# A change to a kernel

A Trainium2 kernel in Tile for eight cores. Each change is traced through the code before it is run; then its result is given, and at the end why.

## The inputs

From the reference program:

~~~python
kernel_name = 'mk_prb_d1_jaxref_r8_314585'
~~~

The reference program's inputs, by name, type and shape, before any split over the cores:

~~~text
L0_attn_x: bfloat16 [4, 1024, 256]
L0_attn_W_kvd: bfloat16 [256, 64]
L0_attn_b_kvd: bfloat16 [64]
L0_attn_W_ku: bfloat16 [64, 2048]
L0_attn_b_ku: bfloat16 [2048]
L0_attn_W_vu: bfloat16 [64, 2048]
L0_attn_b_vu: bfloat16 [2048]
L0_attn_W_kr: bfloat16 [64, 1024]
L0_attn_b_kr: bfloat16 [1024]
L0_attn_W_qd: bfloat16 [256, 192]
L0_attn_b_qd: bfloat16 [192]
L0_attn_W_qu: bfloat16 [192, 2048]
L0_attn_b_qu: bfloat16 [2048]
L0_attn_W_qr: bfloat16 [192, 1024]
L0_attn_b_qr: bfloat16 [1024]
L0_attn_W_o: bfloat16 [2048, 256]
L0_attn_b_o: bfloat16 [256]
L0_ffn_weight: bfloat16 [256, 256]
L0_ffn_bias: bfloat16 [256]
~~~

## The kernel

This version passes the check below. Lines that stand in the diff are not repeated here, as marked.

~~~python
import numpy as np
import concourse.bass as bass
import concourse.tile as tile
from concourse import mybir
F32 = mybir.dt.float32
F16 = mybir.dt.float16
BF = mybir.dt.bfloat16
I32 = mybir.dt.int32
ACT = mybir.ActivationFunctionType
ALU = mybir.AluOpType
AX = mybir.AxisListType
PSUM = bass.MemoryType.PSUM
ALL = [list(range(8))]
def input_shard_spec():
    hb = "hbm"
    return {
        "L0_attn_x": (("core_a", "core_b"), None, None),
        "L0_attn_W_ku": (None, hb),
        "L0_attn_b_ku": (hb,),
        "L0_attn_W_vu": (None, hb),
        "L0_attn_b_vu": (hb,),
        "L0_attn_W_kr": (None, hb),
        "L0_attn_b_kr": (hb,),
        "L0_attn_W_qu": (None, hb),
        "L0_attn_b_qu": (hb,),
        "L0_attn_W_qr": (None, hb),
        "L0_attn_b_qr": (hb,),
        "L0_attn_W_o": (hb, None),
    }
def _tables():
    inv = 1.0 / 10000.0 ** (np.arange(0, 64, 2) / 64.0)
    ang = inv[:, None] * np.arange(1024)[None, :]
    c, s = np.cos(ang), np.sin(ang)
    cos = np.concatenate([c, c, c, c], 0).astype(np.float16)
    sin = np.concatenate([-s, s, -s, s], 0).astype(np.float16)
    return np.stack([cos, sin], 1)
def kernel(tc, ins, outs):
    nc = tc.nc
# ... lines 39 to 224 stand in the diff
            bsum = cst.tile([128, 256], F32, name="bsum")
            G_.tensor_add(bsum[:], bo[:, 0, :], bo[:, 1, :])
# ... lines 227 to 340 stand in the diff
~~~

## The check

Each version is built for the chip and then run in the instruction-level simulator with its race detector on. The run must end, and the outputs must be finite and agree with the reference within bounds. A version can fail by a data race, a semaphore race, a deadlock, NaN or inf, wrong values, a read of memory that it has not written, or a refusal by the build. The simulator fills memory that was never written with NaN and refuses most reads of bytes that still belong to an earlier tile. Tile gives a tile its slot at its first write; tiles of one tag take their slots in the order in which the code first writes them, while other ready work may be reordered; a deadlock over slots is found when the kernel is built.

## Change 1, to the kernel above

~~~diff
--- before.py
+++ after.py
@@ -39,186 +39,186 @@
     g = lambda n: ins["L0_attn_" + n]
     out = outs[0]
     sc = float(1.0 / np.sqrt(192.0))
+    ET = mybir.EngineType
     tabs_d = nc.inline_tensor(_tables(), name="ropetab")
-    id16_d = nc.inline_tensor(np.eye(128, dtype=np.float16), name="id16")
+    eye = np.eye(128, dtype=np.float16)
+    idp_d = nc.inline_tensor(np.stack([eye, eye[np.arange(128) ^ 32]], 1), name="idp")
     with (
         tc.tile_pool(name="cst", bufs=1) as cst,
         tc.tile_pool(name="wrk", bufs=2) as wrk,
         tc.tile_pool(name="pp", bufs=3) as pp,
         tc.tile_pool(name="psS", bufs=2, space=PSUM) as psS,
         tc.tile_pool(name="psT", bufs=2, space=PSUM) as psT,
-        tc.tile_pool(name="psC", bufs=2, space=PSUM) as psC,
+        tc.tile_pool(name="psM", bufs=1, space=PSUM) as psM,
+        tc.tile_pool(name="psC", bufs=1, space=PSUM) as psC,
     ):
         S_, A_, V_, G_, T_ = nc.sync, nc.scalar, nc.vector, nc.gpsimd, nc.tensor
-        A_.preload_act_table(ACT.Exp)
         xr = g("x")[0].rearrange("(t p) c -> p t c", p=128)
         xt = [cst.tile([128, 4, 256], BF, name=f"xt{h}") for h in range(2)]
-        S_.dma_start(xt[0][:], xr[:, 0:4, :])
-        id16 = cst.tile([128, 128], F16, name="id16t")
-        A_.dma_start(id16[:], id16_d[:, :])
+        idp = cst.tile([128, 2, 128], F16, name="idpt")
         wcat = cst.tile([128, 2, 256], BF, name="wcat")
-        S_.dma_start(wcat[:, :, 0:192], g("W_qd").rearrange("(k p) c -> p k c", p=128))
-        S_.dma_start(wcat[:, :, 192:256], g("W_kvd").rearrange("(k p) c -> p k c", p=128))
         wkv = cst.tile([128, 1024], BF, name="wkv")
-        A_.dma_start(wkv[0:64, :], g("W_ku")[:, :])
-        A_.dma_start(wkv[64:128, :], g("W_vu")[:, :])
         wqua = cst.tile([128, 1024], BF, name="wqua")
         wqub = cst.tile([64, 1024], BF, name="wqub")
-        A_.dma_start(wqua[:], g("W_qu")[0:128, :])
-        A_.dma_start(wqub[:], g("W_qu")[128:192, :])
         brow = cst.tile([26, 128], BF, name="brow")
-        G_.dma_start(brow[16:17, :], g("b_qd")[0:128].rearrange("(t p) -> t p", t=1))
-        G_.dma_start(brow[17:18, 0:64], g("b_qd")[128:192].rearrange("(t p) -> t p", t=1))
-        G_.dma_start(brow[17:18, 64:128], g("b_kvd").rearrange("(t p) -> t p", t=1))
-        G_.dma_start(brow[0:8, :], g("b_qu").rearrange("(t p) -> t p", p=128))
-        G_.dma_start(brow[8:12, :], g("b_qr").rearrange("(t p) -> t p", p=128))
-        G_.dma_start(brow[12:16, :], g("b_kr").rearrange("(t p) -> t p", p=128))
-        G_.dma_start(brow[18:26, :], g("b_vu").rearrange("(t p) -> t p", p=128))
         wq1 = cst.tile([128, 512], BF, name="wq1")
         wq2 = cst.tile([128, 512], BF, name="wq2")
         wkr = cst.tile([128, 512], BF, name="wkr")
-        a1 = cst.tile([128, 4, 2, 64], F16, name="a1")
-        a2 = cst.tile([128, 4, 2, 64], F16, name="a2")
-        V_.memset(wq2[64:128, :].bitcast(F32), 0.0)
-        V_.memset(wkr[0:64, :].bitcast(F32), 0.0)
-        V_.memset(a2[64:128].rearrange("p a b c -> p (a b c)").bitcast(F32), 0.0)
+        tabs = cst.tile([128, 2, 1024], F16, name="tabs")
+        wo = cst.tile([128, 8, 256], BF, name="wo")
+        wf = cst.tile([128, 2, 256], BF, name="wf")
+        bo = cst.tile([128, 2, 256], BF, name="bo")
+        row = lambda ap, p=128: ap.rearrange("(t p) -> t p", p=p)
+        S_.dma_start(xt[0][:], xr[:, 0:4, :])
+        A_.dma_start(idp[:], idp_d[:, :, :])
+        A_.dma_start(wqua[:], g("W_qu")[0:128, :])
+        A_.dma_start(wkv[0:64, :], g("W_ku")[:, :])
+        A_.dma_start(wkv[64:128, :], g("W_vu")[:, :])
+        A_.dma_start(wqub[:], g("W_qu")[128:192, :])
+        S_.dma_start(wcat[:, :, 0:192], g("W_qd").rearrange("(k p) c -> p k c", p=128))
+        S_.dma_start(wcat[:, :, 192:256], g("W_kvd").rearrange("(k p) c -> p k c", p=128))
+        G_.dma_start(brow[16:17, :], row(g("b_qd")[0:128]))
+        G_.dma_start(brow[17:18, 0:64], row(g("b_qd")[128:192], 64))
+        G_.dma_start(brow[17:18, 64:128], row(g("b_kvd"), 64))
+        G_.dma_start(brow[0:8, :], row(g("b_qu")))
+        G_.dma_start(brow[8:12, :], row(g("b_qr")))
+        G_.dma_start(brow[12:16, :], row(g("b_kr")))
+        S_.dma_start(brow[18:26, :], row(g("b_vu")))
         S_.dma_start(wkr[64:128, :], g("W_kr")[:, :])
         S_.dma_start(wq1[:], g("W_qr")[0:128, :])
         S_.dma_start(wq2[0:64, :], g("W_qr")[128:192, :])
-        tabs = cst.tile([128, 2, 1024], F16, name="tabs")
         S_.dma_start(tabs[:, :, 0:512], tabs_d[:, :, 0:512])
         S_.dma_start(xt[1][:], xr[:, 4:8, :])
         S_.dma_start(tabs[:, :, 512:1024], tabs_d[:, :, 512:1024])
-        wo = cst.tile([128, 8, 256], BF, name="wo")
-        G_.dma_start(wo[:], g("W_o").rearrange("(h d) c -> d h c", d=128))
-        wf = cst.tile([128, 2, 256], BF, name="wf")
-        G_.dma_start(wf[:], ins["L0_ffn_weight"].rearrange("(t p) c -> p t c", p=128))
-        bo = cst.tile([128, 2, 256], BF, name="bo")
-        G_.dma_start(bo[:, 0, :], g("b_o")[:].partition_broadcast(128))
-        G_.dma_start(bo[:, 1, :], ins["L0_ffn_bias"][:].partition_broadcast(128))
+        A_.preload_act_table(ACT.Exp)
+        id16 = idp[:, 0, :]
+        perm = idp[:, 1, :]
         idb = cst.tile([128, 128], BF, name="idb")
-        V_.tensor_copy(idb[:], id16[:])
         cmask = cst.tile([128, 128], BF, name="cmask")
-        V_.memset(cmask[:], 0.0)
-        G_.affine_select(cmask[:], cmask[:], pattern=[[-1, 128]], compare_op=ALU.is_ge,
-                         fill=-1.0e9, base=0, channel_multiplier=1)
         mhalf = cst.tile([128, 4], F32, name="mhalf")
-        V_.memset(mhalf[:], -0.5)
+        a1 = cst.tile([128, 4, 2, 64], F16, name="a1")
+        a2 = cst.tile([128, 4, 2, 64], F16, name="a2")
         xnT = [cst.tile([128, 2, 512], F16, name=f"xnT{h}") for h in range(2)]
         m0 = [cst.tile([128, 512], F16, name=f"m0_{h}") for h in range(2)]
         m1 = [cst.tile([128, 512], F16, name=f"m1_{h}") for h in range(2)]
-        KQ = [cst.tile([128, 2, 8, 512], F16, name=f"KQ{h}") for h in range(2)]
+        KQ = [cst.tile([128, 8, 2, 512], F16, name=f"KQ{h}") for h in range(2)]
         Vt = [cst.tile([128, 4, 65], F16, name=f"Vt{h}") for h in range(2)]
-        for h in range(2):
-            V_.memset(Vt[h][:, :, 64:65], 1.0)
         bT = cst.tile([128, 26], F32, name="bT")
         bTh = cst.tile([128, 26], BF, name="bTh")
         bqr = cst.tile([128, 4], F32, name="bqr")
-        p = psC.tile([128, 26], BF, name="ctx")
-        T_.transpose(p[:], brow[:], idb[0:26, 0:26])
-        V_.tensor_copy(bT[:], p[:])
-        V_.tensor_copy(bTh[:], bT[:])
-        V_.tensor_scalar_mul(bqr[:], bT[:, 8:12], sc)
-        def ln(h):
-            st = wrk.tile([128, 4, 6], F32, name="st")
-            mv = wrk.tile([128, 4, 2], F32, name="mv")
-            for t in range(4):
-                V_.bn_stats(st[:, t, :], xt[h][:, t, :])
-            for t in range(4):
-                V_.bn_aggr(mv[:, t, :], st[:, t, :])
-            ve = wrk.tile([128, 4], F32, name="ve")
-            rs = wrk.tile([128, 4], F32, name="rs")
-            V_.tensor_scalar_add(ve[:], mv[:, :, 1], 1e-5)
-            G_.tensor_tensor(rs[:], ve[:], mhalf[:], op=ALU.pow)
-            xn = wrk.tile([128, 4, 256], F16, name="xn")
-            for t in range(4):
-                V_.tensor_scalar(xn[:, t, :], xt[h][:, t, :], mv[:, t, 0:1], rs[:, t:t + 1],
-                                 op0=ALU.subtract, op1=ALU.mult)
-            return xn
-        def proj(h, xn):
-            px = psT.tile([128, 2, 512], F16, name="T")
-            for t in range(4):
-                for k in range(2):
-                    T_.transpose(px[:, k, t * 128:(t + 1) * 128], xn[:, t, k * 128:(k + 1) * 128], id16[:])
-            V_.tensor_copy(xnT[h][:], px[:])
-            pq = psS.tile([128, 2, 512], F32, name="S")
-            for m in (1, 0):
-                for k in range(2):
-                    T_.matmul(pq[:, m, :], wcat[:, k, m * 128:(m + 1) * 128], xnT[h][:, k, :],
-                              start=(k == 0), stop=(k == 1))
-            V_.tensor_scalar_add(m1[h][:], pq[:, 1, :], bT[:, 17:18])
-            A_.activation(m0[h][:], pq[:, 0, :], ACT.Identity, bias=bT[:, 16:17])
-            KTv = KQ[h][:, 0].rearrange("p (t e) s -> p t e s", e=2)
-            src = m1[h][64:128, :].unsqueeze(1).broadcast_to([64, 4, 512])
-            S_.dma_start(KTv[64:128, :, 0, :], src)
-            S_.dma_start(KTv[0:64, :, 1, :], src)
-            pv = psC.tile([128, 4, 128], F16, name="ctx")
-            for b in range(4):
-                T_.transpose(pv[:, b, :], m1[h][:, b * 128:(b + 1) * 128], id16[:])
-            V_.tensor_copy(Vt[h][:, :, 0:64], pv[:, :, 64:128])
-        def prep_pair(h, t):
-            cs = slice(t * 128, (t + 1) * 128)
-            hs = slice(h * 512, (h + 1) * 512)
-            ps = psS.tile([128, 2, 512], F32, name="S")
-            T_.matmul(ps[:, 0, :], wkr[:, cs], m1[h][:], start=True, stop=True)
-            T_.matmul(ps[:, 1, :], wq1[:, cs], m0[h][:], start=True, stop=False)
-            T_.matmul(ps[:, 1, :], wq2[:, cs], m1[h][:], start=False, stop=True)
-            r = wrk.tile([128, 2, 512], F16, name="raw", bufs=3)
-            w = wrk.tile([128, 2, 512], F16, name="sw", bufs=3)
-            A_.activation(r[:, 0, :], ps[:, 0, :], ACT.Identity, bias=bT[:, 12 + t:13 + t])
-            A_.activation(r[:, 1, :], ps[:, 1, :], ACT.Identity, bias=bqr[:, t:t + 1], scale=sc)
-            for a, b in ((0, 32), (32, 0), (64, 96), (96, 64)):
-                S_.dma_start(w[a:a + 32], r[b:b + 32])
-            pl = psT.tile([128, 512], F32, name="T")
-            T_.matmul(pl[:], a1v[:, t], m0[h][:], start=True, stop=False)
-            T_.matmul(pl[:], a2v[:, t], m1[h][:], start=False, stop=True)
-            tmp = wrk.tile([128, 512], F16, name="lat")
-            A_.activation(tmp[:], pl[:], ACT.Identity, bias=lb[:, t:t + 1], scale=sc)
-            S_.dma_start(KQ[h][0:64, 1, 2 * t + 1, :], tmp[0:64])
-            S_.dma_start(KQ[h][64:128, 1, 2 * t, :], tmp[64:128])
-            cosb = tabs[:, 0, hs].unsqueeze(1).broadcast_to([128, 2, 512])
-            sinb = tabs[:, 1, hs].unsqueeze(1).broadcast_to([128, 2, 512])
-            (V_ if h == 0 else G_).tensor_mul(r[:], r[:], cosb)
-            V_.tensor_mul(w[:], w[:], sinb)
-            V_.tensor_add(KQ[h][0:64, :, 2 * t, :], r[0:64], w[0:64])
-            (V_ if h == 0 else G_).tensor_add(KQ[h][64:128, :, 2 * t + 1, :], r[64:128], w[64:128])
         wkvT = cst.tile([128, 8, 128], BF, name="wkvT")
         wquTa = cst.tile([128, 8, 128], BF, name="wquTa")
         wquTb = cst.tile([128, 8, 64], BF, name="wquTb")
         lb = cst.tile([128, 4], F32, name="lb")
-        for src, dst, n in ((wkv, wkvT, 128), (wqua, wquTa, 128), (wqub, wquTb, 64)):
-            p = psT.tile([128, 8, n], BF, name="T")
-            for h in range(8):
-                T_.transpose(p[:, h, :], src[:, h * 128:(h + 1) * 128], idb[0:n, 0:n])
-            A_.copy(dst[:], p[:])
-        xn0 = ln(0)
-        proj(0, xn0)
-        pa = psS.tile([128, 2, 4, 2, 64], F32, name="S")
-        pl = psC.tile([128, 4], F32, name="ctx")
-        for h in range(8):
-            T_.matmul(pa[:, 0, h // 2, 1 - h % 2, :], wquTa[:, h, :], wkvT[:, h, 0:64], start=True, stop=True)
-        for h in range(8):
-            T_.matmul(pa[0:64, 1, h // 2, 1 - h % 2, :], wquTb[:, h, :], wkvT[:, h, 0:64], start=True, stop=True)
-        for h in range(8):
-            e = 1 - h % 2
-            T_.matmul(pl[e * 64:(e + 1) * 64, h // 2:h // 2 + 1], wkvT[:, h, 0:64], bTh[:, h:h + 1],
-                      start=True, stop=True)
-        A_.copy(a1[:], pa[:, 0])
-        A_.copy(a2[0:64], pa[0:64, 1])
-        V_.tensor_scalar_mul(lb[:], pl[:], sc)
-        a1v = a1[:].rearrange("p t e k -> p t (e k)")
-        a2v = a2[:].rearrange("p t e k -> p t (e k)")
         Mt = cst.tile([128, 4, 256], F16, name="Mt")
         bwT = cst.tile([128, 2, 256], F16, name="bwT")
         bias2 = cst.tile([128, 256], F32, name="bias2")
         xb = [cst.tile([128, 4, 256], F32, name=f"xb{h}") for h in range(2)]
-        def out_weights():
-            pm = psS.tile([128, 4, 256], F32, name="S")
-            for h in range(8):
-                t, e = h // 2, h % 2
+        a1v = a1[:].rearrange("p t e k -> p t (e k)")
+        a2v = a2[:].rearrange("p t e k -> p t (e k)")
+        V_.memset(mhalf[:], -0.5)
+        V_.memset(wq2[64:128, :].bitcast(F32), 0.0)
+        V_.memset(wkr[0:64, :].bitcast(F32), 0.0)
+        V_.memset(a2[64:128].rearrange("p a b c -> p (a b c)").bitcast(F32), 0.0)
+        V_.memset(cmask[:], 0.0)
+        for h in range(2):
+            V_.memset(Vt[h][:, :, 64:65], 1.0)
+        class LN:
+            def __init__(s, h):
+                s.h = h
+            def stats(s):
+                st = wrk.tile([128, 4, 6], F32, name="st")
+                s.mv = wrk.tile([128, 4, 2], F32, name="mv")
+                for t in range(4):
+                    V_.bn_stats(st[:, t, :], xt[s.h][:, t, :])
+                for t in range(4):
+                    V_.bn_aggr(s.mv[:, t, :], st[:, t, :])
+                ve = wrk.tile([128, 4], F32, name="ve")
+                s.rs = wrk.tile([128, 4], F32, name="rs")
+                V_.tensor_scalar_add(ve[:], s.mv[:, :, 1], 1e-5)
+                G_.tensor_tensor(s.rs[:], ve[:], mhalf[:], op=ALU.pow)
+            def scale(s):
+                s.xn = wrk.tile([128, 4, 256], F16, name="xn")
+                for t in range(4):
+                    V_.tensor_scalar(s.xn[:, t, :], xt[s.h][:, t, :], s.mv[:, t, 0:1], s.rs[:, t:t + 1],
+                                     op0=ALU.subtract, op1=ALU.mult)
+            def tr(s):
+                px = psT.tile([128, 2, 512], F16, name="T")
+                for t in range(4):
+                    for k in range(2):
+                        T_.transpose(px[:, k, t * 128:(t + 1) * 128], s.xn[:, t, k * 128:(k + 1) * 128], id16)
+                V_.tensor_copy(xnT[s.h][:], px[:])
+        def proj(h, m, pool, nm):
+            pq = pool.tile([128, 512], F32, name=nm)
+            for k in range(2):
+                T_.matmul(pq[:], wcat[:, k, m * 128:(m + 1) * 128], xnT[h][:, k, :], start=(k == 0), stop=(k == 1))
+            if m == 1:
+                V_.tensor_scalar_add(m1[h][:], pq[:], bT[:, 17:18])
+                KTv = KQ[h][:, :, 0, :].rearrange("p (t e) s -> p t e s", e=2)
+                src = m1[h][64:128, :].unsqueeze(1).broadcast_to([64, 4, 512])
+                S_.dma_start(KTv[64:128, :, 0, :], src)
+                S_.dma_start(KTv[0:64, :, 1, :], src)
+            else:
+                A_.activation(m0[h][:], pq[:], ACT.Identity, bias=bT[:, 16:17])
+        def vals(h):
+            pv = psC.tile([128, 4, 128], F16, name="ctx")
+            for b in range(4):
+                T_.transpose(pv[:, b, :], m1[h][:, b * 128:(b + 1) * 128], id16)
+            V_.tensor_copy(Vt[h][:, :, 0:64], pv[:, :, 64:128])
+        class Prep:
+            def __init__(s, h, t):
+                s.h, s.t = h, t
+                s.cs = slice(t * 128, (t + 1) * 128)
+                tb = tabs[:, :, h * 512:(h + 1) * 512].unsqueeze(2).broadcast_to([128, 2, 2, 512])
+                s.cos, s.sin = tb[:, 0], tb[:, 1]
+            def raw(s, pools):
+                s.r = wrk.tile([128, 2, 512], F16, name="raw", bufs=4)
+                pk = pools[0][0].tile([128, 512], F32, name=pools[0][1])
+                T_.matmul(pk[:], wkr[:, s.cs], m1[s.h][:], start=True, stop=True)
+                A_.activation(s.r[:, 0, :], pk[:], ACT.Identity, bias=bT[:, 12 + s.t:13 + s.t])
+                pq = pools[1][0].tile([128, 512], F32, name=pools[1][1])
+                T_.matmul(pq[:], wq1[:, s.cs], m0[s.h][:], start=True, stop=False)
+                T_.matmul(pq[:], wq2[:, s.cs], m1[s.h][:], start=False, stop=True)
+                A_.activation(s.r[:, 1, :], pq[:], ACT.Identity, bias=bqr[:, s.t:s.t + 1], scale=sc)
+            def swap(s):
+                s.w = wrk.tile([128, 2, 512], F16, name="sw", bufs=4)
+                for a, b in ((0, 32), (32, 0), (64, 96), (96, 64)):
+                    S_.dma_start(s.w[a:a + 32], s.r[b:b + 32])
+            def lat(s, direct, pool, nm):
+                pl = pool.tile([128, 512], F32, name=nm)
+                T_.matmul(pl[:], a1v[:, s.t], m0[s.h][:], start=True, stop=False)
+                T_.matmul(pl[:], a2v[:, s.t], m1[s.h][:], start=False, stop=True)
+                o, e = KQ[s.h][0:64, 2 * s.t + 1, 1, :], KQ[s.h][64:128, 2 * s.t, 1, :]
+                if direct:
+                    A_.activation(e, pl[64:128], ACT.Identity, bias=lb[64:128, s.t:s.t + 1], scale=sc)
+                    A_.activation(o, pl[0:64], ACT.Identity, bias=lb[0:64, s.t:s.t + 1], scale=sc)
+                else:
+                    tmp = wrk.tile([128, 512], F16, name="lat")
+                    A_.activation(tmp[:], pl[:], ACT.Identity, bias=lb[:, s.t:s.t + 1], scale=sc)
+                    S_.dma_start(o, tmp[0:64])
+                    S_.dma_start(e, tmp[64:128])
+            def fast(s):
+                s.w = wrk.tile([128, 2, 512], F16, name="sw", bufs=4)
+                pw = psS.tile([128, 2, 512], F32, name="S")
+                for j in range(2):
+                    T_.matmul(pw[:, j, :], perm, s.r[:, j, :], start=True, stop=True)
+                V_.tensor_mul(s.r[:], s.r[:], s.cos)
+                V_.tensor_mul(s.w[:], pw[:], s.sin)
+            def mul(s):
+                G_.tensor_mul(s.r[:], s.r[:], s.cos)
+            def mul2(s):
+                V_.tensor_mul(s.w[:], s.w[:], s.sin)
+            def add(s, eng):
+                V_.tensor_add(KQ[s.h][0:64, 2 * s.t, :, :], s.r[0:64], s.w[0:64])
+                eng.tensor_add(KQ[s.h][64:128, 2 * s.t + 1, :, :], s.r[64:128], s.w[64:128])
+        def outw(j):
+            pm = psM.tile([128, 2, 256], F32, name="M")
+            for h in range(4 * j, 4 * j + 4):
+                t, e = h // 2 - 2 * j, h % 2
                 T_.matmul(pm[e * 64:(e + 1) * 64, t, :], wkvT[:, h, 64:128], wo[:, h, :], start=True, stop=True)
-            A_.copy(Mt[:], pm[:])
-            pb = psT.tile([128, 256], F32, name="T")
+            A_.copy(Mt[:, 2 * j:2 * j + 2, :], pm[:])
+        def outb():
+            pb = psM.tile([128, 256], F32, name="M")
             for h in range(8):
                 T_.matmul(pb[:], bTh[:, 18 + h:19 + h].broadcast_to([128, 128]), wo[:, h, :],
                           start=(h == 0), stop=(h == 7))
@@ -227,114 +227,256 @@
             V_.scalar_tensor_tensor(bias2[:], pb[:], 2.0, bsum[:], op0=ALU.mult, op1=ALU.add)
             for h in range(2):
                 G_.tensor_add(xb[h][:], xt[h][:], bias2[:].unsqueeze(1).broadcast_to([128, 4, 256]))
+        bwn = cst.tile([128, 2, 256], F16, name="bwn")
+        def ffnw():
             al = cst.tile([128, 2], F32, name="al")
             V_.tensor_reduce(al[:], wf[:], axis=AX.X, op=ALU.add, apply_absolute_value=True)
             V_.tensor_scalar_mul(al[:], al[:], 1.0 / 512.0)
-            bwn = cst.tile([128, 2, 256], F16, name="bwn")
             V_.tensor_scalar(bwn[:], wf[:], 0.0, 2.0, op0=ALU.is_ge, op1=ALU.mult)
             for t in range(2):
                 V_.tensor_scalar(bwn[:, t, :], bwn[:, t, :], 1.0, al[:, t:t + 1], op0=ALU.subtract, op1=ALU.mult)
-            p = psT.tile([128, 2, 256], F16, name="T")
+        def ffnt():
+            p = psM.tile([128, 2, 256], F16, name="M")
             for k in range(2):
                 for t in range(2):
-                    T_.transpose(p[:, k, t * 128:(t + 1) * 128], bwn[:, t, k * 128:(k + 1) * 128], id16[:])
+                    T_.transpose(p[:, k, t * 128:(t + 1) * 128], bwn[:, t, k * 128:(k + 1) * 128], id16)
             V_.tensor_copy(bwT[:], p[:])
         every = [cst.tile([128, 8, 256], BF, name=f"ev{i}") for i in range(8)]
         mine = [cst.tile([128, 256], BF, name=f"mi{i}") for i in range(8)]
         cn = [cst.tile([128, 8, 64], F16, name=f"cn{i}") for i in range(8)]
-        cnt = [0]
-        def scores(S, i, h):
-            hf, ii = i // 4, i % 4
-            nk = 128 * (i + 1)
-            q = KQ[hf][:, 1, h, ii * 128:(ii + 1) * 128]
-            for c in range(hf + 1):
-                n = min(512, nk - c * 512)
-                T_.matmul(S[:, c * 512:c * 512 + n], q, KQ[c][:, 0, h, 0:n], start=True, stop=(c != hf))
-            T_.matmul(S[:, i * 128:(i + 1) * 128], idb[:], cmask[:], start=False, stop=True)
-        def pv(Tp, P, n, nb, heads, ctx, c0):
-            for b in range(n):
-                T_.transpose(Tp[:, b, :], P[:, b, :], id16[:])
-            PT = pp.tile([128, 8, 128], F16, name="PT")
-            cnt[0] += 1
-            if cnt[0] % 3 == 0:
-                A_.copy(PT[:, 0:n, :], Tp[:, 0:n, :])
-            else:
-                V_.tensor_copy(PT[:, 0:n, :], Tp[:, 0:n, :])
-            for e in range(heads):
-                for b in range(nb):
-                    T_.matmul(ctx[:, c0 + e, :], PT[:, e * nb + b, :], Vt[b // 4][:, b % 4, :],
-                              start=(b == 0), stop=(b == nb - 1))
+        class Unit:
+            def __init__(s, i, heads, c0=0, last=True):
+                s.i, s.heads, s.c0, s.last = i, heads, c0, last
+                s.nh, s.nb, s.nk = len(heads), i + 1, 128 * (i + 1)
+                s.st = s.nk if i < 2 or i > 3 else 512
+            def scores(s):
+                s.S = psS.tile([128, 1024], F32, name="S")
+                hf, ii = s.i // 4, s.i % 4
+                for e, h in enumerate(s.heads):
+                    q = KQ[hf][:, h, 1, ii * 128:(ii + 1) * 128]
+                    o = e * s.st
+                    for c in range(hf + 1):
+                        n = min(512, s.nk - c * 512)
+                        T_.matmul(s.S[:, o + c * 512:o + c * 512 + n], q, KQ[c][:, h, 0, 0:n],
+                                  start=True, stop=(c != hf))
+                    T_.matmul(s.S[:, o + s.i * 128:o + s.nk], idb[:], cmask[:], start=False, stop=True)
+            def rowmax(s):
+                s.nm = wrk.tile([128, 8], F32, name="nm", bufs=4)
+                v = s.S[:, 0:s.nh * s.st].rearrange("p (e k) -> p e k", k=s.st)[:, :, 0:s.nk]
+                V_.tensor_reduce(s.nm[:, 0:s.nh], v, axis=AX.X, op=ALU.max, negate=True)
+            def exp(s):
+                s.P = pp.tile([128, 8, 128], F16, name="P")
+                for e in range(s.nh):
+                    A_.activation(s.P[:, e * s.nb:(e + 1) * s.nb, :].rearrange("p b k -> p (b k)"),
+                                  s.S[:, e * s.st:e * s.st + s.nk], ACT.Exp, bias=s.nm[:, e:e + 1])
+            def tr(s):
+                s.n = s.nh * s.nb
+                s.Tp = psT.tile([128, 8, 128], F16, name="T")
+                for b in range(s.n):
+                    T_.transpose(s.Tp[:, b, :], s.P[:, b, :], id16)
+            def copy(s, act):
+                s.PT = pp.tile([128, 8, 128], F16, name="PT")
+                (A_.copy if act else V_.tensor_copy)(s.PT[:, 0:s.n, :], s.Tp[:, 0:s.n, :])
+            def pv(s, ctxs):
+                for e in range(s.nh):
+                    c, o = ctxs(s.heads[e])
+                    for b in range(s.nb):
+                        T_.matmul(c[:, o, :], s.PT[:, e * s.nb + b, :], Vt[b // 4][:, b % 4, :],
+                                  start=(b == 0), stop=(b == s.nb - 1))
         def norm(ctx, n, dst):
             rl = wrk.tile([128, 4], F32, name="rl", bufs=4)
             V_.reciprocal(rl[:, 0:n], ctx[:, 0:n, 64])
             V_.tensor_mul(dst, ctx[:, 0:n, 0:64], rl[:, 0:n].unsqueeze(2).broadcast_to([128, n, 64]))
-        def unit_pair(t, i):
-            nk = 128 * (i + 1)
-            S = psS.tile([128, 2, 512], F32, name="S")
-            for e in range(2):
-                scores(S[:, e], i, 2 * t + e)
-            nm = wrk.tile([128, 2], F32, name="nm", bufs=4)
-            V_.tensor_reduce(nm[:], S[:, :, 0:nk], axis=AX.X, op=ALU.max, negate=True)
-            P = pp.tile([128, 8, 128], F16, name="P")
-            n = 2 * (i + 1)
-            for e in range(2):
-                A_.activation(P[:, e * (i + 1):(e + 1) * (i + 1), :].rearrange("p b k -> p (b k)"), S[:, e, 0:nk],
-                              ACT.Exp, bias=nm[:, e:e + 1])
-            Tp = psT.tile([128, 8, 128], F16, name="T")
-            ctx = psC.tile([128, 2, 65], F32, name="ctx")
-            pv(Tp, P, n, i + 1, 2, ctx, 0)
-            norm(ctx, 2, cn[i][:, 2 * t:2 * t + 2, :])
-        def unit_one(h, i, ctx):
-            nk = 128 * (i + 1)
-            S = psS.tile([128, 1024], F32, name="S")
-            scores(S, i, h)
-            nm = wrk.tile([128, 2], F32, name="nm", bufs=4)
-            V_.tensor_reduce(nm[:, 0:1], S[:, 0:nk], axis=AX.X, op=ALU.max, negate=True)
-            P = pp.tile([128, 8, 128], F16, name="P")
-            A_.activation(P[:, 0:i + 1, :].rearrange("p b k -> p (b k)"), S[:, 0:nk], ACT.Exp, bias=nm[:, 0:1])
-            Tp = psT.tile([128, 8, 128], F16, name="T")
-            pv(Tp, P, i + 1, i + 1, 1, ctx, h % 4)
-        def out_chunk(cc, i, last):
-            hf, ii = i // 4, i % 4
-            pt = psT.tile([128, 4, 128], F16, name="T")
-            cnf = cn[i][:].rearrange("p h k -> p (h k)")
+        class Out:
+            def __init__(s, cc, i):
+                s.cc, s.i, s.hf, s.ii = cc, i, i // 4, i % 4
+            def ffn(s):
+                s.po = psM.tile([128, 256], F32, name="M")
+                for k in range(2):
+                    T_.matmul(s.po[:], xnT[s.hf][:, k, s.ii * 128:(s.ii + 1) * 128], bwT[:, k, :],
+                              start=(k == 0), stop=False)
+            def tr(s, lo=0, hi=4):
+                pt = psT.tile([128, 4, 128], F16, name="T")
+                cnf = cn[s.i][:].rearrange("p h k -> p (h k)")
+                for t in range(lo, hi):
+                    T_.transpose(pt[:, t, :], cnf[:, t * 128:(t + 1) * 128], id16)
+                s.cT = wrk.tile([128, 4, 128], F16, name="cT")
+                A_.copy(s.cT[:, lo:hi, :], pt[:, lo:hi, :])
+            def mm(s, lo=0, hi=4):
+                for t in range(lo, hi):
+                    T_.matmul(s.po[:], s.cT[:, t, :], Mt[:, t, :], start=False, stop=(t == 3))
+            def send(s):
+                i, cc = s.i, s.cc
+                V_.scalar_tensor_tensor(mine[i][:], xb[s.hf][:, s.ii, :], 0.5, s.po[:], op0=ALU.mult, op1=ALU.add)
+                cc.remote_dma_broadcast_einops(every[i][:], mine[i][:], remote_sem=cc.sems[i],
+                                               repeat="R p f -> S p R f")
+            def fin(s, eng):
+                i, cc = s.i, s.cc
+                cc.wait_inc(cc.sems[i], 16, acquire=[every[i][:]])
+                o = wrk.tile([128, 4, 256], BF, name="o")
+                ev = every[i][:].rearrange("p (b e) c -> p b e c", e=2)
+                eng.tensor_add(o[:], ev[:, :, 0, :], ev[:, :, 1, :])
+                S_.dma_start(out[:, i * 128:(i + 1) * 128, :].rearrange("b p c -> p b c"), o[:])
+        def body(cc):
+            L0, L1 = LN(0), LN(1)
+            L0.stats()
+            V_.tensor_copy(idb[:], id16)
+            G_.affine_select(cmask[:], cmask[:], pattern=[[-1, 128]], compare_op=ALU.is_ge,
+                             fill=-1.0e9, base=0, channel_multiplier=1)
+            G_.dma_start(wo[:], g("W_o").rearrange("(h d) c -> d h c", d=128))
+            G_.dma_start(wf[:], ins["L0_ffn_weight"].rearrange("(t p) c -> p t c", p=128))
+            G_.dma_start(bo[:, 0, :], g("b_o")[:].partition_broadcast(128))
+            G_.dma_start(bo[:, 1, :], ins["L0_ffn_bias"][:].partition_broadcast(128))
+            def wtr(src, dst, n):
+                p = psT.tile([128, 8, n], BF, name="T")
+                for h in range(8):
+                    T_.transpose(p[:, h, :], src[:, h * 128:(h + 1) * 128], idb[0:n, 0:n])
+                A_.copy(dst[:], p[:])
+            wtr(wqua, wquTa, 128)
+            wtr(wkv, wkvT, 128)
+            p = psC.tile([128, 26], BF, name="ctx")
+            T_.transpose(p[:], brow[:], idb[0:26, 0:26])
+            L0.scale()
+            L0.tr()
+            V_.tensor_copy(bT[:], p[:])
+            V_.tensor_copy(bTh[:], bT[:])
+            V_.tensor_scalar_mul(bqr[:], bT[:, 8:12], sc)
+            wtr(wqub, wquTb, 64)
+            proj(0, 1, psM, "M")
+            proj(0, 0, psS, "S")
+            pa = psS.tile([128, 2, 4, 2, 64], F32, name="S")
+            pl = psC.tile([128, 4], F32, name="ctx")
+            for h in range(8):
+                T_.matmul(pa[:, 0, h // 2, 1 - h % 2, :], wquTa[:, h, :], wkvT[:, h, 0:64], start=True, stop=True)
+            for h in range(8):
+                T_.matmul(pa[0:64, 1, h // 2, 1 - h % 2, :], wquTb[:, h, :], wkvT[:, h, 0:64], start=True, stop=True)
+            for h in range(8):
+                e = 1 - h % 2
+                T_.matmul(pl[e * 64:(e + 1) * 64, h // 2:h // 2 + 1], wkvT[:, h, 0:64], bTh[:, h:h + 1],
+                          start=True, stop=True)
+            pr = {(h, t): Prep(h, t) for h in range(2) for t in range(4)}
+            q = pr[0, 0]
+            q.raw([(psM, "M"), (psT, "T")])
+            A_.copy(a1[:], pa[:, 0])
+            A_.copy(a2[0:64], pa[0:64, 1])
+            V_.tensor_scalar_mul(lb[:], pl[:], sc)
+            q.fast()
+            q.lat(True, psM, "M")
+            vals(0)
+            q.add(V_)
+            M = [(psM, "M"), (psM, "M")]
+            def prep1(h, t):
+                q = pr[h, t]
+                q.raw(M)
+                q.swap()
+                q.mul()
+                q.lat(False, psM, "M")
+            prep1(0, 1)
+            units = []
             for t in range(4):
-                T_.transpose(pt[:, t, :], cnf[:, t * 128:(t + 1) * 128], id16[:])
-            cT = wrk.tile([128, 4, 128], F16, name="cT")
-            A_.copy(cT[:], pt[:])
-            po = psT.tile([128, 256], F32, name="T")
-            for k in range(2):
-                T_.matmul(po[:], xnT[hf][:, k, ii * 128:(ii + 1) * 128], bwT[:, k, :], start=(k == 0), stop=False)
-            for t in range(4):
-                T_.matmul(po[:], cT[:, t, :], Mt[:, t, :], start=False, stop=(t == 3))
-            V_.scalar_tensor_tensor(mine[i][:], xb[hf][:, ii, :], 0.5, po[:], op0=ALU.mult, op1=ALU.add)
-            cc.remote_dma_broadcast_einops(every[i][:], mine[i][:], remote_sem=cc.sems[i], repeat="R p f -> S p R f")
-            cc.wait_inc(cc.sems[i], 16, acquire=[every[i][:]])
-            o = wrk.tile([128, 4, 256], BF, name="o")
-            ev = every[i][:].rearrange("p (b e) c -> p b e c", e=2)
-            (V_ if last else G_).tensor_add(o[:], ev[:, :, 0, :], ev[:, :, 1, :])
-            S_.dma_start(out[:, i * 128:(i + 1) * 128, :].rearrange("b p c -> p b c"), o[:])
+                units += [Unit(3, [2 * t, 2 * t + 1]), Unit(2, [2 * t, 2 * t + 1])]
+                if t % 2 == 1:
+                    units.append(Unit(1, [2 * t - 2, 2 * t - 1, 2 * t, 2 * t + 1]))
+            units.append(Unit(0, list(range(8))))
+            n1 = len(units)
+            order = (5, 6, 7, 4)
+            for i in order:
+                units += [Unit(i, [h]) for h in range(8)]
+            N = len(units)
+            fill = {}
+            def at(n, f):
+                fill.setdefault(n, []).append(f)
+            def rope(h, t, eng=G_):
+                def f():
+                    pr[h, t].mul2()
+                    pr[h, t].add(eng)
+                return f
+            at(0, L1.stats)
+            at(0, lambda: prep1(0, 2))
+            at(0, rope(0, 1))
+            at(1, L1.scale)
+            at(1, L1.tr)
+            at(2, lambda: proj(1, 1, psM, "M"))
+            at(2, rope(0, 2))
+            at(3, lambda: proj(1, 0, psM, "M"))
+            at(3, lambda: prep1(0, 3))
+            at(4, lambda: prep1(1, 0))
+            at(5, rope(0, 3))
+            at(5, lambda: vals(1))
+            at(6, lambda: prep1(1, 1))
+            at(6, rope(1, 0))
+            at(7, lambda: outw(0))
+            at(7, lambda: prep1(1, 2))
+            at(8, rope(1, 1))
+            at(8, lambda: outw(1))
+            at(9, rope(1, 2))
+            at(9, lambda: prep1(1, 3))
+            at(10, outb)
+            at(11, ffnw)
+            at(12, ffnt)
+            at(12, rope(1, 3))
+            outs_ = {i: Out(cc, i) for i in range(8)}
+            for j, i in enumerate((3, 2, 1, 0)):
+                o = outs_[i]
+                at(14 + 3 * j, o.tr)
+                at(15 + 3 * j, o.ffn)
+                at(15 + 3 * j, o.mm)
+                at(15 + 3 * j, o.send)
+                at(16 + 3 * j, lambda o=o: o.fin(G_))
+            for j, i in enumerate(order[:-1]):
+                o = outs_[i]
+                b = n1 + 8 * (j + 1) + 1
+                at(b, o.tr)
+                at(b + 1, o.ffn)
+                at(b + 1, o.mm)
+                at(b + 1, o.send)
+                at(b + 3, lambda o=o: o.fin(G_))
+            pend = []
+            def finish(k):
+                u = units[k]
+                if k < n1:
+                    groups = [u.heads[a:a + 4] for a in range(0, u.nh, 4)]
+                    full = u.heads
+                    for gr in groups:
+                        ctx = psC.tile([128, 4, 65], F32, name="ctx")
+                        u2 = [h for h in gr]
+                        for e, h in enumerate(u2):
+                            ee = full.index(h)
+                            for b in range(u.nb):
+                                T_.matmul(ctx[:, e, :], u.PT[:, ee * u.nb + b, :], Vt[b // 4][:, b % 4, :],
+                                          start=(b == 0), stop=(b == u.nb - 1))
+                        norm(ctx, len(gr), cn[u.i][:, gr[0]:gr[0] + len(gr), :])
+                else:
+                    h = u.heads[0]
+                    if h % 4 == 0:
+                        state["ctx"] = psC.tile([128, 4, 65], F32, name="ctx")
+                    ctx = state["ctx"]
+                    u.pv(lambda hh: (ctx, hh % 4))
+                    if h % 4 == 3:
+                        norm(ctx, 4, cn[u.i][:, h - 3:h + 1, :])
+            state = {}
+            units[0].scores()
+            units[0].rowmax()
+            units[0].exp()
+            units[1].scores()
+            units[1].rowmax()
+            for k in range(N):
+                if k + 1 < N:
+                    units[k + 1].exp()
+                units[k].tr()
+                units[k].copy(k >= n1 and k % 2 == 1)
+                if k + 2 < N:
+                    units[k + 2].scores()
+                    units[k + 2].rowmax()
+                finish(k)
+                for f in fill.get(k, []):
+                    f()
+            o = outs_[order[-1]]
+            o.tr()
+            o.ffn()
+            o.mm()
+            o.send()
+            o.fin(V_)
         with tc.collective(replica_groups=ALL, shared_outs=[e[:] for e in every], sems=8) as cc:
-            for t in range(4):
-                prep_pair(0, t)
-                if t == 1:
-                    xn1 = ln(1)
-                    proj(1, xn1)
-                for i in range(4):
-                    unit_pair(t, i)
-                    if t == 0 and i == 1:
-                        out_weights()
-                    if t == 2 and i % 2 == 1:
-                        prep_pair(1, i // 2)
-                    if t == 3 and i % 2 == 1:
-                        prep_pair(1, 2 + i // 2)
-            order = (5, 6, 7, 4)
-            for n, i in enumerate(order):
-                for gq in range(2):
-                    ctx = psC.tile([128, 4, 65], F32, name="ctx")
-                    for h in range(gq * 4, gq * 4 + 4):
-                        unit_one(h, i, ctx)
-                        if n == 0 and h % 2 == 1:
-                            out_chunk(cc, h // 2, False)
-                    norm(ctx, 4, cn[i][:, gq * 4:gq * 4 + 4, :])
-                out_chunk(cc, i, n == 3)
+            with tc.manual_schedule(engines={ET.PE, ET.Activation, ET.DVE}):
+                body(cc)
~~~

### Trace

1. Hunks in order.
   - Constants and loads: `id16_d` becomes `idp_d` (identity plus a 32-xor permutation). `psM` (1 slot) is added and `psC` falls to 1. The loads and memsets move to the top.
   - `KQ` changes layout from [128, 2, 8, 512] to [128, 8, 2, 512].
   - `LN`, `proj`, `vals`, `Prep`, `outw`, `outb`, `ffnw` and `ffnt` replace the old helpers. They touch tags S, T, M, ctx, raw, sw and lat.
   - `Unit`, `Out` and `body` replace the per-pair loops with a list `units`, a table `fill`, and a loop over k.
   - The collective now wraps `body(cc)` in `manual_schedule` for PE, Activation and DVE.

2. PSUM space. `psS` holds 1024 F32, which is 4 KiB or 2 banks, twice, so 4 banks. `psT` at 2 KiB, twice, is 2 banks. `psM` is 1 (512 F32), and `psC` is 1 (the largest tile is [128, 4, 128] F16, 1 KiB). The total is 8 of 8 banks, which fits. SBUF growth is small: two F16 scratch tags gain one 2 KiB buffer each and `idp` gains 256 bytes.

3. New operands. `perm` is symmetric, since i^32 is its own inverse, so `matmul(pw, perm, r)` swaps 32-row blocks as the four DMAs of `swap` do. `V_.tensor_mul(s.w[:], pw[:], s.sin)` has one PSUM input, which the Trainium skill's PSUM page allows VectorE (at most one). GpSimd ops such as `G_.tensor_mul(s.r...)` touch only SBUF. The direct `lat` reads `pl[64:128]` and writes partitions 64:128 of `KQ`, lane for lane.

4. Does the preamble deadlock on slots when three engines keep written order? `wtr(wqua)` and `wtr(wkv)` take both T slots, and `L0.tr` takes the first again after its `A_.copy`. The ctx tile `p` is read by `tensor_copy(bT)` before `pl` is written, and `pl` is read for `lb` before `vals(0)`. On S: `proj(0, 0, psS)` takes slot 0, `pa` slot 1, and `pw` reuses slot 0 after the `m0` activation. Each M tile is read before the next M write. Every release stands earlier in the text than the next first write, so no cycle appears here.

5. Building `units`. t=0 gives index 0 = `Unit(3,[0,1])` and 1 = `Unit(2,[0,1])`. t=1 gives 2 = `Unit(3,[2,3])`, 3 = `Unit(2,[2,3])`, 4 = `Unit(1,[0..3])`. t=2 gives 5 and 6 (heads 4, 5). t=3 gives 7 and 8 (heads 6, 7) and 9 = `Unit(1,[4..7])`. Index 10 is `Unit(0, 0..7)`. So n1 = 11 and N = 43.

6. Who writes `KQ[0]` for heads 0 and 1 before `units[0].scores()`? `q.lat(True, ...)` and `q.add(V_)` write the query halves and the roped key halves, and the DMAs in `proj(0, 1, ...)` write the latent key halves. All stand before it. Units 0 and 1 are covered.

7. Who writes heads 2 and 3 before unit 2? For pair (0,1), `prep1(0, 1)` runs before the loop and does `raw`, `swap`, `mul` and `lat`. `lat` writes `KQ[0][0:64, 3, 1, :]` and `KQ[0][64:128, 2, 1, :]`. The remaining halves, `KQ[0][0:64, 2, :, :]` and `KQ[0][64:128, 3, :, :]`, come only from `add`, reached through `at(0, rope(0, 1))`.

8. Trip k=0 in written order: `units[1].exp()`, `units[0].tr()`, `units[0].copy(...)`, then `units[k + 2].scores()` with k+2 = 2, its `rowmax`, `finish(0)`, and only then `for f in fill.get(k, [])`. The list for 0 is `L1.stats`, `prep1(0, 2)`, `rope(0, 1)`. So unit 2's scores stand before the `add` for pair (0,1).

9. What does that read touch? For h=2, `q = KQ[0][:, 2, 1, 384:512]` and `KQ[0][:, 2, 0, 0:512]` span all 128 partitions. Partitions 0:64 of both have no writer yet: the latent DMA `KTv[64:128, :, 0, :]` covers even heads only on 64:128, and `lat` covers the even head's query only on 64:128. For h=3, partitions 64:128 are bare in the same way.

10. Could something order the write first? Dependencies follow traced order, so the later `add` waits on the earlier matmul as a write after read, and no wait on the add is placed before the matmul. PE and DVE are also held to written order, and `V_.tensor_add(KQ[s.h][0:64, ...])` follows the `rowmax` of unit 2 on DVE, which needs that matmul. Nor did any earlier line fill these bytes: no memset of `KQ` is printed, and `cst` tiles are allocated once with bufs=1. The matmul therefore meets bytes that hold the simulator's NaN fill, on every schedule.

11. Other pairs. Heads 4 and 5 start at unit 5, scored at k=3, and `rope(0, 2)` is at 2, in time. Heads 6 and 7 start at unit 7, scored at k=5 before `fill[5]`, while `rope(0, 3)` is in `fill[5]`: the same fault again.
    For the second half, units 11, 13, 15 and 17 are scored at k=9, 11, 13 and 15, against ropes at 6, 8, 9 and 12. These are in time, and `vals(1)` at 5 precedes them all.

12. Scratch slots in the loop. The fifth `raw` tile, for (1,0) at k=4, takes the slot of (0,0), already added. Later ones take those of (0,1), (0,2) and (0,3), released at 0, 2 and 5 before k=6, 7 and 9. S for unit k+2 follows the exp of unit k. Does `po` in M overlap another M tile? `ffn`, `mm` and `send` are adjacent in each list, for example at k=21 for blocks 1 and then 5, so each `po` is read before the next is written. No deadlock follows from these.

13. Accumulation in a shared bank. Unit 1 places heads 256 wide, two per bank. Each head's group is closed by its mask matmul before the next head's `start=True` clears the bits, so no partial sum is lost; groups are sequential.

14. Output stage. Blocks 3 to 0 start at k=14, after units 0 to 10 finish. Block 5 starts at 20 after unit 18, and block 7 at 36 after unit 34. `Mt`, `bwT` and `xb` are written by k=8, 12 and 10. Each of the eight blocks has its own semaphore, awaited once for 16.

15. Weighing. The slot orders and the output stage close. The read of `KQ[0]` for heads 2 and 3 ahead of `rope(0, 1)` is certain and comes in the first loop trip; heads 6 and 7 repeat it. NaN in the scores would be its consequence, and the first event is the read of never-written bytes. The version is expected to fail by reading memory that was not written.

Verdict before the run: it reads memory that it has not written, or goes out of bounds (chance of passing: 4 in 100).

### Result

The version read memory that it had not written, or went out of bounds.

~~~text
concourse.bass_interp.WorkerFailure: Worker process crashed during simulation: 1 (exit code 1), 2 (exit code 1), 3 (exit code 1), 4 (exit code 1), 5 (exit code 1), 6 (exit code 1), 7 (exit code 1), 8 (exit code 1)
Worker 1 raised RuntimeError: Attempt to read data for sbuf tensor KQ0_163 (id: 32) accessed memory that's partially uninitialized
(The other workers' errors are in this exception's `raised`, and on stderr.)
~~~

## Trying a fix

Steps 8 to 11 found it: `KQ0_163` in the message is `KQ[0]`, whose bytes for heads 2 and 3 `units[2].scores()` reads before `rope(0, 1)`; heads 6 and 7 repeat it at k=5. Each rope must precede those scores, so it moves before the loop or to k=4.

~~~diff
--- before.py
+++ after.py
@@ -394,5 +394,4 @@
             at(0, L1.stats)
             at(0, lambda: prep1(0, 2))
-            at(0, rope(0, 1))
             at(1, L1.scale)
             at(1, L1.tr)
@@ -402,5 +401,5 @@
             at(3, lambda: prep1(0, 3))
             at(4, lambda: prep1(1, 0))
-            at(5, rope(0, 3))
+            at(4, rope(0, 3))
             at(5, lambda: vals(1))
             at(6, lambda: prep1(1, 1))
@@ -461,4 +460,5 @@
             units[1].scores()
             units[1].rowmax()
+            rope(0, 1)()
             for k in range(N):
                 if k + 1 < N:
~~~

Unit 2 is scored in trip 0, now after the rope of pair (0,1); unit 7 in trip 5, now after that of (0,3), whose prep is in `fill[3]`. No tile is added, and the four `raw` and `sw` slots are released earlier. DVE waits there for swap DMAs and a GpSimd product issued earlier. The main risk is a second fault in the rewritten output stage or a race that the first crash hid. Chance of passing: 77 in 100.

The patched version passed the check.

The run confirms the repair: both ropes now stand before the scores that need them, so the patch cures the fault; the patched version was not run on a chip. Neither move was tested alone. Given up is the place of each rope's VectorE work behind unit 2's or unit 7's `rowmax`. Running the `fill` loop ahead of the scores call would also place both ropes in time by the printed order; it was not run. "slots are released earlier" holds only for pairs (0,1) and (0,3).

## Why change 1 failed

The check bans most reads of bytes that were never written, this matmul's among them, and dependencies follow traced order, so a later write can only wait for an earlier read and never supply it.

In the original kernel, `prep_pair(0, t)` stood before `unit_pair(t, i)`, which protected the first half's reads. A chip would be harmed too: the matmul would use leftover SBUF bytes (not run).

The trace in hindsight. Steps 7 to 10 decided it. Step 1 is false in "The loads and memsets move to the top": the `wo`, `wf` and two `bo` loads move into `body`, after `L0.stats()`. Nothing later rests on it. Step 2 is false in calling [128, 4, 128] F16 the largest `psC` tile: `ctx` at [128, 4, 65] F32 takes 1040 bytes per partition against 1024. It still fits one 2 KiB bank, so the total of 8 banks stands.

The counts n1 = 11 and N = 43 recount, as do the second-half scores at k=9, 11, 13 and 15. Step 11's second fault is real in the code, but no run showed it alone: the first fault stopped the failing version, and the patched version mends both.

The passing run supports steps 4, 12 and 14, since the patched version keeps the preamble, the unit list and the output stage; only the two ropes stand earlier.

To carry over. When a loop scores work two units ahead and runs preparation from a per-trip table, check that every byte a read touches has a writer traced before that read. Here, for each unit k from 2 on, the writers of both partition halves must stand before the scores call of trip k-2, and not in that trip's later fill.
